# A change to a kernel

A Trainium2 kernel in raw Bass. Each change is traced through the code before it is run; then its result is given, and at the end why.

## The inputs

From the reference program:

~~~python
kernel_name = 'mk_vit_tower_cls_d1_tok_img1024_r4_d450f7'
~~~

The reference program's inputs, by name, type and shape:

~~~text
x: float32 [128, 3, 224, 224]
cls_tok: float32 [1, 1, 256]
L0_tok_W: float32 [256, 768]
L0_tok_b: float32 [256]
L0_attn_W_DQ: float32 [128, 16]
L0_attn_W_UQ: float32 [16, 128]
L0_attn_W_DKV: float32 [256, 16]
L0_attn_W_UKV: float32 [32, 256]
L0_attn_W_QR: float32 [64, 16]
L0_attn_W_KR: float32 [64, 16]
L0_attn_W_O: float32 [16, 16]
L0_attn_q_norm_w: float32 [16]
L0_attn_k_norm_w: float32 [16]
L0_ffn_cn_w1: float32 [256, 256]
L0_ffn_cn_b1: float32 [256]
L0_ffn_cn_w2: float32 [256, 128]
L0_ffn_cn_b2: float32 [128]
L0_ffn_cn_w3: float32 [128, 64]
L0_ffn_cn_b3: float32 [64]
L0_ffn_cn_w4: float32 [64, 1]
L0_ffn_cn_b4: float32 [1]
L0_ffn_gc_w1: float32 [256, 128]
L0_ffn_gc_b1: float32 [128]
L0_ffn_gc_w2: float32 [128, 64]
L0_ffn_gc_b2: float32 [64]
L0_ffn_gc_w3: float32 [64, 1]
L0_ffn_gc_b3: float32 [1]
L0_ffn_adaptive_range: float32 [1]
~~~

## The kernel

This version passes the check below. Parts that the changes do not touch are left out, as marked.

~~~python
from contextlib import ExitStack
import concourse.bass as bass
from concourse import mybir
F32 = mybir.dt.float32
BF16 = mybir.dt.bfloat16
F32R = mybir.dt.float32r
ALU = mybir.AluOpType
ACT = mybir.ActivationFunctionType
AX = mybir.AxisListType
P = 128
D = 256
FT = D // P
H = 16
HD = D // H
SLOT = 32
# ... lines 16 to 21 left out
Q, K, V, R = range(4)
def build(nc, a, out):
    B, _, KT, NP = a["x"].shape
    T = NP + 1
    TS = [P, T - P]
    T1 = TS[1]
    TE = T + T % 2
# ... lines 29 to 36 left out
    with ctx:
        def sb(name, shape, dt=F32):
            return ctx.enter_context(nc.sbuf_tensor(name, shape, dt))
        def sem(name):
            return ctx.enter_context(nc.semaphore(name))
        ps = ctx.enter_context(nc.psum_tensor("ps", [P, 8, 512], F32))
# ... lines 43 to 47 left out
        ident = sb("ident", [P, P])
        ident_b = sb("ident_b", [P, P], BF16)
        ident_r = sb("ident_r", [P, P], F32R)
        pair_sel = sb("pair_sel", [P, H // 2], F32R)
        parity = sb("parity", [P, 2])
        mask0 = sb("mask0", [P, 4, P], BF16)
        mask1 = sb("mask1", [P, 2, E1], BF16)
# ... lines 55 to 86 left out
        xb = sb("xb", [P, 2, KT, T])
        h = sb("h", [P, 4, 2, D])
        h1 = sb("h1", [P, 2, 2, D])
        st = sb("st", [P, 2, 6])
        mv = sb("mv", [P, 2, 2])
        ve = sb("ve", [P, 2, 1])
# ... lines 93 to 99 stand in the diff
        rs = sb("rs", [P, 2, 2 * H])
        xh = sb("xh", [P, 2, 2 * H])
        y2 = sb("y2", [P, 2, 2 * H])
        rms = sb("rms", [P, 2, 2 * H])
        mx = sb("mx", [P, 2, H])
        p0 = sb("p0", [P, 4, 4, T])
        p1 = sb("p1", [P, 4, 4, T1])
        ctxT = sb("ctxT", [P, HG, T])
        rden = sb("rden", [P, 2, H])
        att = sb("att", [P, 2, D])
        mv2 = sb("mv2", [P, 2, 4, 2])
        with ExitStack() as first:
            def sb0(name, shape, dt=F32):
                return first.enter_context(nc.sbuf_tensor(name, shape, dt))
# ... lines 114 to 120 stand in the diff
        hl = sb("hl", [P, 2, 2, 2, D])
        hk = sb("hk", [P, 2, 2, 2, D])
# ... lines 123 to 126 left out
        X = sb("X", [P, 2, 3, FT, N2])
# ... lines 128 to 134 left out
        a3 = sb("a3", [F3, 2, N2])
        th = sb("th", [P, 2, N2])
# ... lines 137 to 148 stand in the diff
        s_cv = sem("dve_constants")
        s_pw = sem("weight_products_ready")
        s_pwc = sem("weight_products_copied")
        x_loaded = [sem("x_loaded0"), sem("x_loaded1")]
        h1_stored = [sem("h1_stored0"), sem("h1_stored1")]
        tok_done = sem("tok_done")
        h_ready = sem("h_ready")
# ... lines 156 to 161 left out
        hnT_ready = sem("hnT_ready")
        qkv_done = sem("qkv_done")
        qkv_ready = sem("qkv_ready")
# ... lines 165 to 176 left out
        q2_ready = sem("q2_ready")
        k2_ready = sem("k2_ready")
        mxP_ready = sem("mxP_ready")
        k_ready = sem("k_ready")
        qk_transposed = sem("qk_transposed")
        qT_ready = sem("qT_ready")
        kT_ready = sem("kT_ready")
        qZ_loaded = sem("q_padded")
        kZ_loaded = [sem("k_padded_pairs0_3"), sem("k_padded_pairs4_7")]
        s_done = sem("scores_done")
        s_max = sem("scores_max")
        mx_transposed = sem("mx_transposed")
        t_done = sem("scoresT_done")
        e_done = sem("exp_done")
        m_done = sem("masked")
        pv_done = sem("pv_done")
        ctx0_ready = sem("ctx0_ready")
        ctx1_ready = sem("ctx1_ready")
        ctx_transposed = sem("ctx_transposed")
        rden_done = sem("rden_done")
        att_ready = sem("att_ready")
# ... lines 198 to 224 left out
        small_w = [
# ... lines 226 to 241 left out
            (gc_b1[:], a["gc_b1"].rearrange("(p o) -> p o", o=1)),
            (gc_b2[:], a["gc_b2"].rearrange("(p o) -> p o", o=1)),
            (gc_b3[:, 0:1], a["gc_b3"].partition_broadcast(P)),
            (ar[:], a["ar"].partition_broadcast(P)),
# ... lines 246 to 263 stand in the diff
        def _(sp):
            for dst, src in small_w:
                sp.dma_start(dst, src).then_inc(s_w, 16)
            sp.wait_ge(s_w, N_W - 16)
            sp.dma_start(tok_add[0:1, 0, :], a["cls"]).then_inc(s_w, 16)
            def load_x(m, par):
                sp.dma_start(xb[:, par, :, 1:T], a["x"][m]).then_inc(x_loaded[par], 16)
            def store_h1(m, par):
                sp.wait_ge(h1_ready, m * 2 + 1)
                sp.dma_start(h1_dram[m, 0:P, :], h1[:, par, 0, :]).then_inc(h1_stored[par], 16)
                sp.wait_ge(h1_ready, m * 2 + 2)
                sp.dma_start(h1_dram[m, P:T, :], h1[0:T1, par, 1, :]).then_inc(h1_stored[par], 16)
            load_x(0, 0)
            load_x(1, 1)
            sp.wait_ge(s_cv, 1)
            sp.wait_ge(s_pwc, 5)
            for n in range(8):
                sp.dma_start(w_qkv[HD * n:HD * n + HD, :, n, :], small[:, :, :]).then_inc(s_blk, 16)
            sp.wait_ge(s_cv, N_CV)
            def pad(dst, src, pairs_, s):
# ... lines 284 to 308 stand in the diff
                for t in range(2):
                    src = h1_dram[:, t * P:t * P + TS[t], :].rearrange("(g n) p d -> g p n d", n=2)
                    sp.dma_start(dst[0:TS[t], c, t, :, :], src[i * 2 + c]).then_inc(s[c], 16)
# ... lines 312 to 340 left out
        def _(pool):
# ... lines 342 to 368 left out
            def select(m, i):
                wait(e_done, m * 12 + 3 * i + 2)
                v = p0[:, i, :, 0:P]
                g.affine_select(out=v, in_=v, compare_op=ALU.is_ge, fill=0.0, base=0,
                                pattern=[[0, HG], [1, P]], channel_multiplier=-1).then_inc(m_done, 1)
                wait(e_done, m * 12 + 3 * i + 3)
                v = p1[:T1, i, :, :]
                g.affine_select(out=v, in_=v, compare_op=ALU.is_ge, fill=0.0, base=0,
                                pattern=[[0, HG], [1, T1]], channel_multiplier=-1).then_inc(m_done, 1)
            def residual(m, r):
                for t in range(2):
                    M = TS[t]
                    pool.wait_ge(att_ready, m * 2 + t + 1)
                    if later(m, 2):
# ... lines 383 to 404 stand in the diff
                pool.wait_ge(ve2_done[c], i + 1)
                g.tensor_tensor(rstd2[:, c, :], ve2[:, c, :], power[:, 0:4], ALU.pow).then_inc(rstd2_done[c], 1)
            with pool.Fori(0, PAIRS) as i:
# ... lines 408 to 410 left out
        def _(act):
            s = nc.scalar
# ... lines 413 to 419 stand in the diff
                                 ps[:, (b0, b1)[jj], 0:2 * TE].rearrange("p (a b) -> p a b", b=TE)[:, :, 0:T],
                                 ACT.Exp).then_inc(e_done, 1)
                act.wait_ge(t_done, m * 12 + 3 * i + 3)
                s.activation(p1[:T1, i, :, :], ps[:T1, b2, 0:4 * E1].rearrange("p (a b) -> p a b", b=E1)[:, :, 0:T1],
                             ACT.Exp).then_inc(e_done, 1)
            def hnT_copy(m, t):
                act.wait_ge(hnT_done, m * 2 + t + 1)
# ... lines 427 to 438 stand in the diff
                act.wait_ge(ss_ready, n)
                s.activation(ls[:M, t, :], ss[:M, t, :], ACT.Ln, bias=rms_eps[:M, 0:1], scale=1.0 / HD)\
# ... lines 441 to 495 stand in the diff
                    copy(X[:, c, 0, f, :], ps[:, 4 * c + f, 0:N2]).then_inc(x_ready[c], 1)
            def gnet(i, c, l):
                act.wait_ge(g_done[c], i * 3 + l + 1)
                if l == 0:
                    s.activation(ga1[:, c, :], ps[:G1, 4 * c + 3, 0:2], ACT.Gelu, bias=gc_b1[:, 0:1],
                                 scale=1.0 / T).then_inc(g_ready[c], 1)
# ... lines 502 to 563 left out
        def _(dve):
            v = nc.vector
            v.memset(w_qkv[:], 0.0).then_inc(s_cv, 1)
            v.memset(qkv[:], 0.0).then_inc(s_cv, 1)
            v.memset(xb[:, :, :, 0:1], 0.0).then_inc(s_cv, 1)
            v.memset(mxP[:].bitcast(F32), 0.0).then_inc(s_cv, 1)
            v.memset(qZ[:].bitcast(F32), 0.0).then_inc(s_cv, 1)
            v.memset(kZ[:].bitcast(F32), 0.0).then_inc(s_cv, 1)
            v.memset(q2[:].bitcast(F32), 0.0).then_inc(s_cv, 1)
            v.memset(k2[:].bitcast(F32), 0.0).then_inc(s_cv, 1)
            dve.wait_ge(s_cv, 2)
            v.memset(qkv[:, :, :, V, :, HD:HD + 1].rearrange("p a t h o -> p (a t) h o"), 1.0).then_inc(s_cv, 1)
            dve.wait_ge(s_w, N_W)
            v.tensor_scalar(wq_row[:], wq_row[:], float(HD) ** -0.5, None, ALU.mult).then_inc(s_cv, 1)
            dve.wait_ge(s_cv, 10)
            v.tensor_tensor(wk_row[:], wk_row[:], wq_row[:], ALU.mult).then_inc(s_cv, 1)
            dve.wait_ge(s_cp, 10)
            v.memset(mv2[:], 1.0).then_inc(s_cv, 1)
            v.tensor_copy(ident_b[:], ident[:]).then_inc(s_cv, 1)
            v.tensor_copy(ident_r[:], ident[:]).then_inc(s_cv, 1)
            v.tensor_tensor(pair_sel[:], ident[:, 0:H:2], ident[:, 1:H:2], ALU.add).then_inc(s_cv, 1)
            v.tensor_reduce(parity[:], ident[:, 0:H].rearrange("p (j c) -> p c j", c=2), AX.X, ALU.add).then_inc(s_cv, 1)
# ... lines 586 to 613 left out
            def hn_apply(m, par, t):
                M = TS[t]
                dve.wait_ge(rstd_done, m * 2 + t + 1)
                v.tensor_scalar(hn[:M, t, :], h[:M, par, t, :], mv[:M, t, 0:1], rstd[:M, t, :],
                                ALU.subtract, ALU.mult).then_inc(hn_ready, 1)
# ... lines 619 to 632 stand in the diff
                v.tensor_scalar(xh[:M, t, :], ss[:M, t, :], -0.5 / HD, -0.5 * RMS_EPS, ALU.mult, ALU.add)\
                 .then_inc(xh_ready, 1)
                dve.wait_ge(rs_ready, n)
                y = rs[:M, t, :]
                v.tensor_tensor(y2[:M, t, :], y, y, ALU.mult).then_inc(y2_ready, 1)
                dve.wait_ge(xh_ready, n)
                dve.wait_ge(y2_ready, n)
                v.tensor_tensor(y2[:M, t, :], y2[:M, t, :], xh[:M, t, :], ALU.mult).then_inc(y2x_ready, 1)
                dve.wait_ge(y2x_ready, n)
# ... lines 642 to 669 stand in the diff
                v.tensor_copy(ctxT[:, 2 * jj:2 * jj + 2, :], ps[:, W[jj], 0:N2].rearrange("p (a b) -> p a b", b=T))\
                 .then_inc(done, 1)
            def attend(m):
                for t in range(2):
                    M = TS[t]
                    c = ps[:M, CB[t], :].rearrange("p (h d) -> p h d", d=SLOT)
                    dve.wait_ge(ctx_transposed, m * 2 + t + 1)
                    v.reciprocal(rden[:M, t, :], c[:, :, HD]).then_inc(rden_done, 1)
                    dve.wait_ge(rden_done, m * 2 + t + 1)
                    if later(m, 1):
                        dve.wait_ge(h1_ready, m * 2 + t - 1)
                    r = rden[:M, t, :].rearrange("p (h o) -> p h o", o=1).to_broadcast([M, H, HD])
                    v.tensor_tensor(att[:M, t, :].rearrange("p (h d) -> p h d", d=HD), c[:, :, 0:HD], r,
# ... lines 683 to 733 stand in the diff
                    t, n = divmod(k, 2)
                    v.bn_stats(st2[:TS[t], c, k, :], hl[:TS[t], c, t, n, :]).then_inc(bn2_done[c], 1)
                dve.wait_ge(bn2_done[c], i * 4 + 4).then_inc(dve_waits, 1)
                for k in range(4):
                    M = TS[k // 2]
# ... lines 739 to 756 left out
            def update(i, c, cyc, first):
                n = i * CYCLES + cyc + 1
                old, new = X[:, c, state(cyc)], X[:, c, state(cyc + 1)]
# ... lines 760 to 823 left out
        def _(pe):
            t_ = nc.tensor
            pe.wait_ge(s_w, N_W)
            t_.matmul(ps[:HD, 0, 0:HD], wdq[:], wuqT[:], start=True, stop=True).then_inc(s_pw, 1)
            for c in range(2):
                mm = t_.matmul(ps[:HD, 1, 0:HD], wdkv[:, c, :], wukvT[:, c, 0:HD], start=c == 0, stop=c == 1)
            mm.then_inc(s_pw, 1)
            for c in range(2):
                mm = t_.matmul(ps[:HD, 2, 0:HD], wukvT[:, c, HD:2 * HD], wdkv[:, c, :], start=c == 0, stop=c == 1)
# ... lines 833 to 839 left out
            def tok(m, par, t, ks):
                M = TS[t]
                for k in ks:
                    mm = t_.matmul(ps[:M, W[t], 0:D], xb[:, par, k, t * P:t * P + M], w_tok[:, k, :],
                                   start=k == 0, stop=k == KT - 1)
                if KT - 1 in ks:
                    mm.then_inc(tok_done, 1)
# ... lines 847 to 853 stand in the diff
                pe.wait_ge(hn_ready, m * 2 + t + 1)
                for f in range(FT):
                    mm = t_.transpose(ps[:, HB[t], f * T + t * P:f * T + t * P + M],
                                      hn[:M, t, f * P:f * P + P], ident[:M, :M])
# ... lines 858 to 872 stand in the diff
                                   pair_sel[:, j:j + 1].to_broadcast([P, M]), mxP[:, :, queries],
                                   start=False, stop=last)
                    if last:
# ... lines 876 to 883 stand in the diff
                    products(*first[x_])
                if i == 0:
                    pe.wait_ge(mxP_ready, m * 2 + 2)
                for x_ in range(2):
                    less_max(*first[x_], True)
                if i > 1:
                    pe.wait_ge(e_done, n - 3)
                for x_ in range(2):
# ... lines 892 to 908 stand in the diff
                for j2 in range(2):
                    h = 2 * (2 * b + j2)
                    for t in range(2):
                        M = (P, E1)[t]
                        mm = t_.transpose(ps[:, banks[b], j2 * TE + t * P:j2 * TE + t * P + M].bitcast(F32R),
                                          x2[:M, t, h:h + 2, :, :].rearrange("p h s d -> p (h s d)"),
                                          ident_r[:M, :M])
                mm.then_inc(qk_transposed, 1)
            def ctx_transpose(m, t):
                M = TS[t]
                for j in range(4):
# ... lines 920 to 1042 stand in the diff
                    for k in range(4):
                        t, n = divmod(k, 2)
                        M = TS[t]
                        mm = t_.transpose(ps[:, 4 * c + f, n * T + t * P:n * T + t * P + M],
                                          hn2[:M, c, k, f * P:f * P + P], ident[:M, :M])
                    mm.then_inc(x_done[c], 1)
            def gnet(i, c, l):
                b = 4 * c + 3
                if l == 0:
                    pe.wait_ge(gsum_ready[c], i + 1)
                    for f in range(FT):
                        mm = t_.matmul(ps[:G1, b, 0:2], gc_w1[:, f, :], gsum[:, c, f, :], start=f == 0,
                                       stop=f == FT - 1)
                else:
                    pe.wait_ge(g_ready[c], i * 3 + l)
                    mm = t_.matmul(ps[:G2, b, 0:2], gc_w2[:], ga1[:, c, :], start=True, stop=True) if l == 1 else \
                        t_.matmul(ps[:, b, 0:2], gc_w3r[:], ga2[:, c, :], start=True, stop=True)
                mm.then_inc(g_done[c], 1)
            def layer(i, c, cyc, l, prev=True, nxt=True):
                n = (i * CYCLES + cyc) * 5
                last = cyc == CYCLES - 1
                if l == 0:
                    if last and nxt:
                        pe.wait_ge(x_ready[c], i * 2 + 4)
                    for f in range(FT):
# ... lines 1068 to 1071 left out
                        for mt in range(2):
                            mm = t_.matmul(ps[:, 4 * c + mt, 0:N2], cn_w1[:, f, mt * P:mt * P + P],
# ... lines 1074 to 1145 left out
def kernel(**inputs):
# ... lines 1147 to 1152 left out
    B, C, Hh, Ww = x.shape
    S = 16
    gh, gw = Hh // S, Ww // S
    KT = C * S * S // P
# ... lines 1157 to 1184 left out
~~~

## The check

Each version is built for the chip and then run in the instruction-level simulator with its race detector on. The run must end, and the outputs must be finite and agree with the reference within bounds. A version can fail by a data race, a semaphore race, a deadlock, NaN or inf, wrong values, a read of memory that it has not written, or a refusal by the build. The simulator fills memory that was never written with NaN and refuses most reads of bytes that still belong to an earlier tile.

## Change 1, to the kernel above

~~~diff
--- before.py
+++ after.py
@@ -93,7 +93,7 @@
         rstd = sb("rstd", [P, 2, 1])
         hn = sb("hn", [P, 2, D])
         hnT = sb("hnT", [P, FT, T])
-        qkv = sb("qkv", [P, 2, 2, 4, H, SLOT])
+        qkv = sb("qkv", [P, 4, 2, 4, H, HD + 1])
         sq = sb("sq", [P, 2, 2, H, HD])
         ss = sb("ss", [P, 2, 2 * H])
         ls = sb("ls", [P, 2, 2 * H])
@@ -114,7 +114,7 @@
             q2 = sb0("q2", [P, 2, H, 4, HD], F32R)
             k2 = sb0("k2", [P, 2, H, 4, HD], F32R)
             qT = sb0("qT", [P, H // 2, TE], F32R)
-            kT = sb0("kT", [P, H // 2, TE], F32R)
+            kT = sb0("kT", [P, 2, H // 2, TE], F32R)
             qZ = sb0("qZ", [P, 2, H // 2, TE], F32R)
             kZ = sb0("kZ", [P, 2, H // 2, TE], F32R)
             mxP = sb0("mxP", [P, 2, TE], F32R)
@@ -137,12 +137,13 @@
         base = sb("base", [P, 2, FT, N2])
         u0 = sb("u0", [P, 2, N2])
         u1 = sb("u1", [P, 2, N2])
-        SB, SA, TT, TK, W = (1, 2), 0, (3, 4), 5, (6, 7)
-        SETS = ((SB[0], SB[1], SA), (TT[0], TT[1], TK))
-        KB = (TT[0], TT[1], TK, SB[0])
-        QB = (SB[1], SA, TT[0], TT[1])
-        HB = (SB[1], SA)
-        CB = (TK, SB[0])
+        SETS = ((0, 1, 2), (3, 4, 5))
+        RING = (0, 1, 2, 3)
+        W = (6, 7)
+        KB, QB = (3, 4, 0, 1), (2, 3, 4, 5)
+        HB = (4, 5)
+        PB = ((4, 6), (7, 5))
+        MB, CB = 0, (1, 2)
         s_w = sem("weights_loaded")
         s_blk = sem("qkv_blocks_loaded")
         s_cp = sem("pool_constants")
@@ -246,18 +247,16 @@
         ]
         N_CV = 19
         N_W = 16 * (len(small_w) + 1)
-        def images(step):
-            step(-1, 3, False, False, True)
-            step(0, 0, False, True, True)
-            step(1, 1, True, True, True)
-            step(2, 2, True, True, True)
-        def more_images(eng, step):
-            with eng.Fori(0, (B - 4) // 4) as i:
+        def images(eng, step):
+            for n in range(-1, 7):
+                step(n, n % 4)
+            with eng.Fori(0, (B - 8) // 4) as i:
                 for r in range(4):
-                    step(i * 4 + 3 + r, (3 + r) % 4, True, True, True)
-            step(B - 1, 3, True, True, False)
-            step(B, 0, True, False, False)
-            step(B + 1, 1, False, False, False)
+                    step(i * 4 + 7 + r, (3 + r) % 4)
+            for n in range(B - 1, B + 3):
+                step(n, n % 4)
+        def there(m):
+            return not isinstance(m, int) or 0 <= m < B
         def later(m, n):
             return not isinstance(m, int) or m >= n
         @block.sync
@@ -284,25 +283,29 @@
                 for c in range(2):
                     rows = slice(c * P // 2, c * P // 2 + P // 2)
                     sp.dma_start(dst[rows, c, pairs_, :].bitcast(F32), src[rows, pairs_, :].bitcast(F32)).then_inc(s, 16)
-            def step(n, r, old, new, nxt):
-                par = r % 2
-                if later(n, 2):
-                    store_h1(n - 2, par)
-                if new:
+            def step(n, r):
+                par = 1 - r % 2
+                if there(n - 3):
+                    store_h1(n - 3, par)
+                if there(n - 1):
                     for half in range(2):
-                        sp.wait_ge(kT_ready, n * 4 + 2 * half + 2)
-                        pad(kZ, kT, slice(4 * half, 4 * half + 4), kZ_loaded[half])
-                    sp.wait_ge(qT_ready, n * 4 + 4)
+                        sp.wait_ge(kT_ready, n * 4 + 2 * half - 2)
+                        pad(kZ, kT[:, par], slice(4 * half, 4 * half + 4), kZ_loaded[half])
+                    if there(n - 2):
+                        sp.wait_ge(t_done, n * 12 - 12)
+                    else:
+                        sp.wait_ge(qT_ready, n * 4)
                     pad(qZ, qT, slice(0, H // 2), qZ_loaded)
-                if nxt and not (isinstance(n, int) and n + 3 >= B):
+                if there(n + 3):
                     sp.wait_ge(tok_done, n * 2 + 4)
-                    load_x(n + 3, 1 - par)
-            images(step)
+                    load_x(n + 3, par)
+            for n in range(-1, 3):
+                step(n, n % 4)
             with sp.Fori(0, (B - 8) // 4) as i:
                 for r in range(4):
-                    step(i * 4 + 3 + r, (3 + r) % 4, True, True, True)
-            for n in range(B - 5, B + 2):
-                step(n, n % 4, n <= B, n < B, n < B - 1)
+                    step(i * 4 + 3 + r, (3 + r) % 4)
+            for n in range(B - 5, B + 3):
+                step(n, n % 4)
             for par in range(2):
                 sp.wait_ge(h1_stored[par], 16 * B + 1)
             def load2(dst, i, c, s):
@@ -383,22 +386,22 @@
                         pool.wait_ge(h1_stored[r % 2], m * 16 - 16 * (r % 2) + 1)
                     g.tensor_tensor(h1[:M, r % 2, t, :], h[:M, r, t, :], att[:M, t, :], ALU.add)\
                      .then_inc(h1_ready, 1)
-            def step(n, r, old, new, nxt):
-                if later(n, 2):
-                    residual(n - 2, (r + 2) % 4)
-                if old:
-                    select(n - 1, 0)
-                    select(n - 1, 1)
-                if nxt:
+            def step(n, r):
+                if there(n - 3):
+                    residual(n - 3, (r + 1) % 4)
+                if there(n - 2):
+                    select(n - 2, 0)
+                    select(n - 2, 1)
+                if there(n + 1):
                     norm(n + 1, 0)
-                if old:
-                    select(n - 1, 2)
-                    select(n - 1, 3)
-                if nxt:
+                if there(n - 2):
+                    select(n - 2, 2)
+                if there(n + 1):
                     norm(n + 1, 1)
+                if there(n - 2):
+                    select(n - 2, 3)
             pool.wait_ge(s_w, N_W)
-            images(step)
-            more_images(pool, step)
+            images(pool, step)
             def norm2(i, c):
                 wait(mv2_ready[c], i * 4 + 4)
                 g.tensor_scalar(ve2[:, c, :], mv2[:, c, :, 1], LN_EPS, None, ALU.add).then_inc(ve2_done[c], 1)
@@ -413,7 +416,7 @@
             def copy(o, i_):
                 return s.activation(o, i_, ACT.Copy)
             def exps(m, i):
-                b0, b1, b2 = SETS[1 - i % 2]
+                b0, b1, b2 = SETS[i % 2]
                 for jj in range(2):
                     act.wait_ge(t_done, m * 12 + 3 * i + jj + 1)
                     s.activation(p0[:, i, 2 * jj:2 * jj + 2, :],
@@ -427,12 +430,12 @@
                 a, b = t * P, t * P + TS[t]
                 copy(hnT[:, :, a:b], ps[:, HB[t], 0:N2].rearrange("p (f n) -> p f n", f=FT)[:, :, a:b])\
                     .then_inc(hnT_ready, 1)
-            def qkv_copy(m, par, t, f):
-                M = TS[t]
-                bank = ps[:M, W[f], :].rearrange("p (s h d) -> p s h d", s=4, d=HD)
+            def qkv_copy(m, r, t, f):
+                M = TS[t]
+                bank = ps[:M, PB[t][f], :].rearrange("p (s h d) -> p s h d", s=4, d=HD)
                 act.wait_ge(qkv_done, m * 4 + 2 * t + f + 1)
                 s.activation(sq[:M, t, :, 8 * f:8 * f + 8, :], bank[:, Q:K + 1], ACT.Square).then_inc(sq_ready, 1)
-                copy(qkv[:M, par, t, :, 8 * f:8 * f + 8, 0:HD], bank).then_inc(qkv_ready, 1)
+                copy(qkv[:M, r, t, :, 8 * f:8 * f + 8, 0:HD], bank).then_inc(qkv_ready, 1)
             def rms(m, t):
                 M = TS[t]
                 n = m * 2 + t + 1
@@ -441,55 +444,57 @@
                  .then_inc(ls_ready, 1)
                 act.wait_ge(ls_ready, n)
                 s.activation(rs[:M, t, :], ls[:M, t, :], ACT.Exp, scale=-0.5).then_inc(rs_ready, 1)
-            def q_high_part(m, par, t):
+            def q_high_part(m, r, t):
                 M = TS[t]
                 act.wait_ge(qk_normed, m * 2 + t + 1)
-                x_ = qkv[:M, par, t, Q, :, 0:HD].rearrange("p h (o d) -> p h o d", o=1)
+                x_ = qkv[:M, r, t, Q, :, 0:HD].rearrange("p h (o d) -> p h o d", o=1)
                 copy(q2[:M, t, :, 0:3:2, :], x_.to_broadcast([M, H, 2, HD])).then_inc(q_high, 1)
-            def kT_copy(m, b):
+            def kT_copy(m, par, b):
                 act.wait_ge(qk_transposed, m * 8 + b + 1)
-                copy(kT[:, 2 * b:2 * b + 2, :], ps[:, KB[b], 0:2 * TE].rearrange("p (a b) -> p a b", b=TE))\
+                copy(kT[:, par, 2 * b:2 * b + 2, :], ps[:, KB[b], 0:2 * TE].rearrange("p (a b) -> p a b", b=TE))\
                     .then_inc(kT_ready, 1)
             def qT_copy(m, b):
                 act.wait_ge(qk_transposed, m * 8 + 4 + b + 1)
                 copy(qT[:, 2 * b:2 * b + 2, :], ps[:, QB[b], 0:2 * TE].rearrange("p (a b) -> p a b", b=TE))\
                     .then_inc(qT_ready, 1)
-            def step(n, r, old, new, nxt):
-                par = r % 2
-                if new:
-                    qkv_copy(n, par, 0, 0)
-                    qkv_copy(n, par, 0, 1)
-                    qkv_copy(n, par, 1, 0)
-                    qkv_copy(n, par, 1, 1)
-                if old:
-                    exps(n - 1, 0)
-                if new:
+            def step(n, r):
+                if there(n - 1):
+                    for b in range(4):
+                        kT_copy(n - 1, 1 - r % 2, b)
+                if there(n):
                     rms(n, 0)
-                if old:
-                    exps(n - 1, 1)
-                if new:
+                if there(n - 1):
+                    if there(n - 2):
+                        act.wait_ge(qZ_loaded, n * 32 - 32)
+                    qT_copy(n - 1, 0)
+                    qT_copy(n - 1, 1)
+                if there(n):
                     rms(n, 1)
-                if old:
-                    exps(n - 1, 2)
-                if new:
-                    q_high_part(n, par, 0)
-                if old:
-                    exps(n - 1, 3)
-                if new:
-                    q_high_part(n, par, 1)
-                    for b in range(4):
-                        kT_copy(n, b)
-                    for b in range(4):
-                        qT_copy(n, b)
-                if nxt:
+                if there(n - 1):
+                    qT_copy(n - 1, 2)
+                    qT_copy(n - 1, 3)
+                if there(n - 2):
+                    exps(n - 2, 0)
+                    exps(n - 2, 1)
+                if there(n):
+                    q_high_part(n, r, 0)
+                if there(n - 2):
+                    exps(n - 2, 2)
+                if there(n):
+                    q_high_part(n, r, 1)
+                if there(n - 2):
+                    exps(n - 2, 3)
+                if there(n + 1):
                     hnT_copy(n + 1, 0)
                     hnT_copy(n + 1, 1)
+                    for t in range(2):
+                        for f in range(2):
+                            qkv_copy(n + 1, (r + 1) % 4, t, f)
             s.add_instruction(mybir.InstLoadActFuncSet(name=nc.get_next_instruction_name(), ins=[], outs=[],
                                                        engine=s.engine, act_func_set_id=LN_EXP_SET))
             act.wait_ge(s_cv, N_CV)
             act.wait_ge(s_cp, 10)
-            images(step)
-            more_images(act, step)
+            images(act, step)
             def x_copy(i, c):
                 for f in range(FT):
                     act.wait_ge(x_done[c], i * 2 + f + 1)
@@ -619,14 +624,14 @@
             def mxT_copy(m):
                 dve.wait_ge(mx_transposed, m + 1)
                 for c in range(2):
-                    v.tensor_scalar(mxP[:H, c, 0:T], ps[:H, SA, 0:T], parity[:H, c:c + 1], None, ALU.mult)\
+                    v.tensor_scalar(mxP[:H, c, 0:T], ps[:H, MB, 0:T], parity[:H, c:c + 1], None, ALU.mult)\
                      .then_inc(mxP_ready, 1)
             def rms_sum(m, t):
                 M = TS[t]
                 dve.wait_ge(sq_ready, m * 4 + 2 * t + 2)
                 v.tensor_reduce(ss[:M, t, :], sq[:M, t].rearrange("p s h d -> p (s h) d"), AX.X, ALU.add)\
                  .then_inc(ss_ready, 1)
-            def rms_mul(m, par, t):
+            def rms_mul(m, r_, t):
                 M = TS[t]
                 n = m * 2 + t + 1
                 dve.wait_ge(ss_ready, n)
@@ -642,28 +647,30 @@
                 v.scalar_tensor_tensor(rms[:M, t, :], y2[:M, t, :], 1.5, y, ALU.add, ALU.mult)\
                  .then_inc(rms_ready, 1)
                 dve.wait_ge(rms_ready, n)
-                qk = qkv[:M, par, t, Q:K + 1, :, 0:HD]
+                qk = qkv[:M, r_, t, Q:K + 1, :, 0:HD]
                 r = rms[:M, t, :].rearrange("p (s h o) -> p s h o", s=2, o=1).to_broadcast([M, 2, H, HD])
                 v.tensor_tensor(qk, qk, r, ALU.mult).then_inc(qk_normed, 1)
-            def k_sum(m, par, t):
+            def k_sum(m, r, t):
                 M = TS[t]
                 n = m * 2 + t + 1
                 dve.wait_ge(qk_normed, n)
-                k = qkv[:M, par, t, K, :, 0:HD]
+                k = qkv[:M, r, t, K, :, 0:HD]
                 wk = wk_row[:M, :].rearrange("p (o d) -> p o d", o=1).to_broadcast([M, H, HD])
                 v.tensor_tensor(k, k, wk, ALU.mult).then_inc(kw_done, 1)
                 dve.wait_ge(kw_done, n)
-                v.tensor_tensor(k, k, qkv[:M, par, t, R, :, 0:HD], ALU.add).then_inc(k_ready, 1)
+                v.tensor_tensor(k, k, qkv[:M, r, t, R, :, 0:HD], ALU.add).then_inc(k_ready, 1)
                 dve.wait_ge(k_ready, n)
+                if t == 0 and there(m - 1):
+                    dve.wait_ge(qk_transposed, m * 8 - 4)
                 k4 = k.rearrange("p h (o d) -> p h o d", o=1).to_broadcast([M, H, 2, HD])
                 v.tensor_copy(k2[:M, t, :, 0:2, :], k4).then_inc(k_high, 1)
                 dve.wait_ge(k_high, n)
                 v.tensor_tensor(k2[:M, t, :, 2, :], k, k2[:M, t, :, 0, :].bitcast(F32), ALU.subtract)\
                  .then_inc(k2_ready, 1)
-            def q_low_part(m, par, t):
+            def q_low_part(m, r, t):
                 M = TS[t]
                 dve.wait_ge(q_high, m * 2 + t + 1)
-                v.tensor_tensor(q2[:M, t, :, 1, :], qkv[:M, par, t, Q, :, 0:HD], q2[:M, t, :, 0, :].bitcast(F32),
+                v.tensor_tensor(q2[:M, t, :, 1, :], qkv[:M, r, t, Q, :, 0:HD], q2[:M, t, :, 0, :].bitcast(F32),
                                 ALU.subtract).then_inc(q2_ready, 1)
             def ctx_copy(m, jj, done):
                 dve.wait_ge(pv_done, m * 2 + jj + 1)
@@ -683,51 +690,54 @@
                                     ALU.mult).then_inc(att_ready, 1)
             def maxima(m, i):
                 n = m * 12 + 3 * i
-                b0, b1, b2 = SETS[i % 2]
+                b0, b1, b2 = (RING[(3 * i + u) % 4] for u in range(3))
                 dve.wait_ge(s_done, n + 1)
-                v.tensor_reduce(mx[:, 0, 4 * i:4 * i + 4], ps[:, b2, :].rearrange("p (a b) -> p a b", b=P),
+                v.tensor_reduce(mx[:, 0, 4 * i:4 * i + 4], ps[:, b0, :].rearrange("p (a b) -> p a b", b=P),
                                 AX.X, ALU.max, negate=True).then_inc(s_max, 1)
-                for jj in range(2):
+                for jj, b in enumerate((b1, b2)):
                     dve.wait_ge(s_done, n + 2 + jj)
                     v.tensor_reduce(mx[:T1, 1, 4 * i + 2 * jj:4 * i + 2 * jj + 2],
-                                    ps[:T1, (b0, b1)[jj], 0:2 * TE].rearrange("p (a b) -> p a b", b=TE),
+                                    ps[:T1, b, 0:2 * TE].rearrange("p (a b) -> p a b", b=TE),
                                     AX.X, ALU.max, negate=True).then_inc(s_max, 1)
-            def step(n, r, old, new, nxt):
-                par, xr = r % 2, (r + 1) % 4
-                if later(n, 2):
-                    attend(n - 2)
-                if old:
-                    for i in range(4):
-                        maxima(n - 1, i)
-                    mxT_copy(n - 1)
-                if new:
+            def step(n, r):
+                xr = (r + 1) % 4
+                if there(n - 3):
+                    attend(n - 3)
+                if there(n):
                     rms_sum(n, 0)
                     rms_sum(n, 1)
-                if nxt:
+                    rms_mul(n, r, 0)
+                    k_sum(n, r, 0)
+                if there(n + 1):
                     embed(n + 1, xr, 0)
                     stats(n + 1, xr, 0)
-                if new:
-                    rms_mul(n, par, 0)
-                    k_sum(n, par, 0)
-                    rms_mul(n, par, 1)
-                    k_sum(n, par, 1)
-                if nxt:
+                if there(n):
+                    rms_mul(n, r, 1)
+                    k_sum(n, r, 1)
+                if there(n + 1):
                     hn_apply(n + 1, xr, 0)
-                if new:
-                    q_low_part(n, par, 0)
-                if nxt:
+                if there(n):
+                    q_low_part(n, r, 0)
+                if there(n + 1):
                     embed(n + 1, xr, 1)
                     stats(n + 1, xr, 1)
-                if new:
-                    q_low_part(n, par, 1)
-                if old:
-                    ctx_copy(n - 1, 0, ctx0_ready)
-                if nxt:
+                if there(n):
+                    q_low_part(n, r, 1)
+                if there(n - 1):
+                    maxima(n - 1, 0)
+                if there(n + 1):
                     hn_apply(n + 1, xr, 1)
-                if old:
-                    ctx_copy(n - 1, 1, ctx1_ready)
-            images(step)
-            more_images(dve, step)
+                if there(n - 2):
+                    ctx_copy(n - 2, 0, ctx0_ready)
+                if there(n - 1):
+                    maxima(n - 1, 1)
+                if there(n - 2):
+                    ctx_copy(n - 2, 1, ctx1_ready)
+                if there(n - 1):
+                    maxima(n - 1, 2)
+                    maxima(n - 1, 3)
+                    mxT_copy(n - 1)
+            images(dve, step)
             def stats2(i, c):
                 dve.wait_ge(hl_loaded[c], i * 32 + 32)
                 for k in range(4):
@@ -847,7 +857,7 @@
             def mx_transpose(m):
                 for t in range(2):
                     M = TS[t]
-                    mm = t_.transpose(ps[:H, SA, t * P:t * P + M], mx[:M, t, :], ident[:M, :M])
+                    mm = t_.transpose(ps[:H, MB, t * P:t * P + M], mx[:M, t, :], ident[:M, :M])
                 mm.then_inc(mx_transposed, 1)
             def hn_transpose(m, t):
                 M = TS[t]
@@ -858,15 +868,15 @@
                 mm.then_inc(hnT_done, 1)
             def project(m, t, f):
                 M = TS[t]
-                t_.matmul(ps[:M, W[f], :], hnT[:, f, t * P:t * P + M],
+                t_.matmul(ps[:M, PB[t][f], :], hnT[:, f, t * P:t * P + M],
                           w_qkv[:].rearrange("p s h d -> p (s h d)"), start=True, stop=True).then_inc(qkv_done, 1)
-            def scoresT(m, i):
+            def scoresT(m, par, i):
                 n = m * 12 + 3 * i
-                b0, b1, b2 = SETS[1 - i % 2]
+                b0, b1, b2 = SETS[i % 2]
                 def products(b, x_, j, keys, queries):
                     M, N = keys.stop - keys.start, queries.stop - queries.start
                     t_.matmul(ps[:M, b, x_ * 2 * N:x_ * 2 * N + 2 * N].rearrange("p (a b) -> p a b", b=N),
-                              kT[:, j, keys], qZ[:, :, j, queries], start=x_ == 0, stop=False)
+                              kT[:, par, j, keys], qZ[:, :, j, queries], start=x_ == 0, stop=False)
                 def less_max(b, x_, j, keys, queries, last):
                     M, N = keys.stop - keys.start, queries.stop - queries.start
                     mm = t_.matmul(ps[:M, b, x_ * 2 * N:x_ * 2 * N + 2 * N].rearrange("p (a b) -> p a b", b=N),
@@ -876,8 +886,6 @@
                         mm.then_inc(t_done, 1)
                 first = [(b, 0, 2 * i + x_, slice(0, P), slice(0, TE)) for x_, b in enumerate((b0, b1))]
                 second = [(b2, x_, 2 * i + x_, slice(P, T), slice(P, TE)) for x_ in range(2)]
-                if i == 0:
-                    pe.wait_ge(qZ_loaded, m * 32 + 32)
                 for x_ in range(2):
                     if i > 1:
                         pe.wait_ge(e_done, n - 5 + x_)
@@ -892,17 +900,17 @@
                     products(*second[x_])
                 for x_ in range(2):
                     less_max(*second[x_], x_ == 1)
-            def pv(m, par, jj):
+            def pv(m, r, jj):
                 pe.wait_ge(m_done, m * 8 + 4 * jj + 4)
                 for j2 in range(2):
                     j = 2 * jj + j2
                     for i in range(4):
                         t_.matmul(ps[SLOT * i:SLOT * i + HD + 1, W[jj], j2 * T:j2 * T + T],
-                                  qkv[:, par, 0, V, 4 * j + i, 0:HD + 1], p0[:, j, i, :], start=True, stop=False,
+                                  qkv[:, r, 0, V, 4 * j + i, :], p0[:, j, i, :], start=True, stop=False,
                                   tile_position=(0, SLOT * i))
                     for i in range(4):
                         mm = t_.matmul(ps[SLOT * i:SLOT * i + HD + 1, W[jj], j2 * T + P:j2 * T + T],
-                                       qkv[:T1, par, 1, V, 4 * j + i, 0:HD + 1], p1[:T1, j, i, :], start=False, stop=True,
+                                       qkv[:T1, r, 1, V, 4 * j + i, :], p1[:T1, j, i, :], start=False, stop=True,
                                        tile_position=(0, SLOT * i))
                 mm.then_inc(pv_done, 1)
             def qk_transpose(x2, banks, b):
@@ -920,123 +928,133 @@
                     mm = t_.transpose(ps[:M, CB[t], j * P:j * P + P], ctxT[:, j, t * P:t * P + M], ident[:, :])
                 mm.then_inc(ctx_transposed, 1)
             def scores(m, i):
-                n = m * 12 + 3 * i
-                b0, b1, b2 = SETS[i % 2]
-                if i > 1:
-                    pe.wait_ge(s_max, n - 5)
-                for x_ in range(2):
-                    j = 2 * i + x_
-                    t_.matmul(ps[:, b2, x_ * 2 * P:x_ * 2 * P + 2 * P].rearrange("p (a b) -> p a b", b=P),
-                              qT[:, j, 0:P], kZ[:, :, j, 0:P], start=x_ == 0, stop=False)
-                t_.matmul(ps[:, b2, :], ident_b[:], mask0[:].rearrange("p a b -> p (a b)"), start=False, stop=True)\
-                  .then_inc(s_done, 1)
-                for jj, b in enumerate((b0, b1)):
-                    if i > 1:
-                        pe.wait_ge(s_max, n - 4 + jj)
-                    bank = ps[:T1, b, 0:2 * TE].rearrange("p (a b) -> p a b", b=TE)
-                    j = 2 * i + jj
-                    t_.matmul(bank, qT[:, j, P:T], kZ[:, :, j, :], start=True, stop=False)
-                    t_.matmul(bank[:, :, P:TE], ident_b[:T1, :T1], mask1[:T1], start=False, stop=True)\
-                      .then_inc(s_done, 1)
-            def step(n, r, old, new, nxt):
-                o, x, par, xpar = n - 1, n + 1, r % 2, 1 - r % 2
+                for u in range(3):
+                    use = 3 * i + u
+                    b = RING[use % 4]
+                    if use >= 4:
+                        pe.wait_ge(s_max, m * 12 + use - 3)
+                    if u == 0:
+                        for x_ in range(2):
+                            j = 2 * i + x_
+                            t_.matmul(ps[:, b, x_ * 2 * P:x_ * 2 * P + 2 * P].rearrange("p (a b) -> p a b", b=P),
+                                      qT[:, j, 0:P], kZ[:, :, j, 0:P], start=x_ == 0, stop=False)
+                        t_.matmul(ps[:, b, :], ident_b[:], mask0[:].rearrange("p a b -> p (a b)"),
+                                  start=False, stop=True).then_inc(s_done, 1)
+                    else:
+                        j = 2 * i + u - 1
+                        bank = ps[:T1, b, 0:2 * TE].rearrange("p (a b) -> p a b", b=TE)
+                        t_.matmul(bank, qT[:, j, P:T], kZ[:, :, j, :], start=True, stop=False)
+                        t_.matmul(bank[:, :, P:TE], ident_b[:T1, :T1], mask1[:T1], start=False, stop=True)\
+                          .then_inc(s_done, 1)
+            def step(n, r):
+                m, o, x = n - 1, n - 2, n + 1
+                xpar = 1 - r % 2
                 def embed_part(t, part):
-                    tok(x, xpar, t, (2 * part, 2 * part + 1))
-                if new:
-                    if isinstance(n, int) and n == 0:
-                        pe.wait_ge(s_blk, 128)
-                    pe.wait_ge(hnT_ready, n * 2 + 1)
-                    project(n, 0, 0)
-                    project(n, 0, 1)
-                    pe.wait_ge(hnT_ready, n * 2 + 2)
-                if old:
-                    if later(n, 2):
-                        pe.wait_ge(att_ready, n * 2 - 2)
+                    if there(x):
+                        if part == 0:
+                            if t == 0:
+                                pe.wait_ge(x_loaded[xpar], x * 8 + 16 - 8 * xpar)
+                            if there(n):
+                                pe.wait_ge(qkv_ready, n * 4 + 2 + t)
+                        tok(x, xpar, t, (2 * part, 2 * part + 1))
+                if there(m):
+                    pe.wait_ge(k2_ready, n * 2)
+                    qk_transpose(k2, KB, 0)
+                    if there(n):
+                        pe.wait_ge(qkv_ready, n * 4 + 1)
+                    qk_transpose(k2, KB, 1)
+                embed_part(0, 0)
+                if there(m):
+                    if there(o):
+                        pe.wait_ge(mxP_ready, n * 2 - 2)
+                    qk_transpose(k2, KB, 2)
+                    if there(n - 3):
+                        pe.wait_ge(att_ready, n * 2 - 4)
+                    qk_transpose(k2, KB, 3)
+                elif there(n - 3):
+                    pe.wait_ge(att_ready, n * 2 - 4)
+                embed_part(0, 1)
+                if there(m):
+                    pe.wait_ge(q2_ready, n * 2)
+                    qk_transpose(q2, QB, 0)
+                    pe.wait_ge(kT_ready, n * 4 - 3)
+                    qk_transpose(q2, QB, 1)
+                embed_part(0, 2)
+                if there(m):
+                    pe.wait_ge(kT_ready, n * 4 - 2)
+                    qk_transpose(q2, QB, 2)
+                    if there(n):
+                        pe.wait_ge(qkv_ready, n * 4 + 4)
+                    qk_transpose(q2, QB, 3)
+                elif there(n):
+                    pe.wait_ge(qkv_ready, n * 4 + 4)
+                if there(o):
+                    if there(m):
+                        pe.wait_ge(kT_ready, n * 4)
+                        pe.wait_ge(qT_ready, n * 4 - 3)
+                    pe.wait_ge(qZ_loaded, n * 32 - 32)
+                    scoresT(o, r % 2, 0)
+                embed_part(1, 0)
+                if there(o):
+                    if there(m):
+                        pe.wait_ge(qT_ready, n * 4)
+                    scoresT(o, r % 2, 1)
+                embed_part(1, 1)
+                if there(o):
+                    scoresT(o, r % 2, 2)
+                embed_part(1, 2)
+                if there(o):
+                    scoresT(o, r % 2, 3)
+                if there(m):
+                    if there(o):
+                        pe.wait_ge(e_done, n * 12 - 15)
                     pe.wait_ge(qT_ready, n * 4)
                     pe.wait_ge(kZ_loaded[0], n * 32)
-                    scores(o, 0)
-                    scores(o, 1)
-                if new:
-                    pe.wait_ge(qkv_ready, n * 4 + 1)
-                    project(n, 1, 0)
-                if old:
+                    scores(m, 0)
+                if there(o):
+                    pe.wait_ge(e_done, n * 12 - 12)
+                if there(x):
+                    hn_transpose(x, 0)
+                if there(m):
+                    scores(m, 1)
+                if there(o):
+                    if there(x):
+                        pe.wait_ge(h_ready, x * 2 + 1)
+                    pv(o, (r + 2) % 4, 0)
+                if there(x):
+                    hn_transpose(x, 1)
+                if there(o):
+                    if there(x):
+                        pe.wait_ge(h_ready, x * 2 + 2)
+                    pv(o, (r + 2) % 4, 1)
+                if there(m):
                     pe.wait_ge(kZ_loaded[1], n * 32)
-                    scores(o, 2)
-                if new:
-                    pe.wait_ge(qkv_ready, n * 4 + 2)
-                    project(n, 1, 1)
-                if old:
-                    scores(o, 3)
-                if nxt:
-                    pe.wait_ge(x_loaded[xpar], x * 8 + 16 - 8 * xpar)
-                    if new:
-                        pe.wait_ge(qkv_ready, n * 4 + 3)
-                    embed_part(0, 0)
-                if old:
+                    scores(m, 2)
+                if there(x):
+                    if isinstance(n, int) and n == -1:
+                        pe.wait_ge(s_blk, 128)
+                    pe.wait_ge(hnT_ready, x * 2 + 1)
+                    project(x, 0, 0)
+                    if there(o):
+                        pe.wait_ge(ctx0_ready, n - 1)
+                    project(x, 0, 1)
+                if there(m):
+                    scores(m, 3)
+                if there(x):
+                    pe.wait_ge(hnT_ready, x * 2 + 2)
+                    if there(o):
+                        pe.wait_ge(ctx1_ready, n - 1)
+                    project(x, 1, 0)
+                    project(x, 1, 1)
+                if there(m):
                     pe.wait_ge(s_max, n * 12)
-                    mx_transpose(o)
-                if nxt:
-                    embed_part(0, 1)
-                if old:
-                    scoresT(o, 0)
-                if nxt:
-                    embed_part(0, 2)
-                if old:
-                    scoresT(o, 1)
-                if nxt:
-                    if new:
-                        pe.wait_ge(qkv_ready, n * 4 + 4)
-                    embed_part(1, 0)
-                if old:
-                    scoresT(o, 2)
-                if nxt:
-                    embed_part(1, 1)
-                if old:
-                    scoresT(o, 3)
-                if nxt:
-                    embed_part(1, 2)
-                if new:
-                    pe.wait_ge(k2_ready, n * 2 + 2)
-                    if old:
-                        pe.wait_ge(e_done, n * 12 - 3)
-                    qk_transpose(k2, KB, 0)
-                    qk_transpose(k2, KB, 1)
-                    qk_transpose(k2, KB, 2)
-                    if old:
-                        pe.wait_ge(e_done, n * 12)
-                    qk_transpose(k2, KB, 3)
-                if old:
-                    if nxt:
-                        pe.wait_ge(h_ready, x * 2 + 1)
-                    elif new:
-                        pe.wait_ge(qkv_ready, n * 4 + 4)
-                    pv(o, xpar, 0)
-                if new:
-                    pe.wait_ge(q2_ready, n * 2 + 2)
-                    qk_transpose(q2, QB, 0)
-                    qk_transpose(q2, QB, 1)
-                if old:
-                    if nxt:
-                        pe.wait_ge(h_ready, x * 2 + 2)
-                    pv(o, xpar, 1)
-                if new:
-                    pe.wait_ge(kT_ready, n * 4 + 2)
-                    qk_transpose(q2, QB, 2)
-                    qk_transpose(q2, QB, 3)
-                if nxt:
-                    if new:
-                        pe.wait_ge(qT_ready, n * 4 + 2)
-                    hn_transpose(x, 0)
-                    hn_transpose(x, 1)
-                if old:
-                    if new:
-                        pe.wait_ge(kT_ready, n * 4 + 4)
-                    pe.wait_ge(ctx0_ready, n)
-                    pe.wait_ge(ctx1_ready, n)
+                    mx_transpose(m)
+                if there(o):
+                    pe.wait_ge(ctx0_ready, n - 1)
+                    pe.wait_ge(ctx1_ready, n - 1)
                     ctx_transpose(o, 0)
                     ctx_transpose(o, 1)
-            images(step)
-            more_images(pe, step)
+            images(pe, step)
             def x_transpose(i, c):
                 pe.wait_ge(hn2_ready[c], i * 4 + 4)
                 for f in range(FT):
~~~

### Trace

1. The diff, hunk by hunk.
 - `qkv` goes from [P,2,2,4,H,32] to [P,4,2,4,H,17]; `kT` gains a second slot.
 - The bank map becomes `SETS`, `RING`, `PB`, `KB`, `QB`, `HB`, `MB`, `CB`.
 - `images`/`there` replace the flag-driven steps. Attention is one step deeper: scores for n-1, scoresT and pv for n-2, residual for n-3.
 - SP, Pool, Act, DVE and PE steps are rewritten with new waits. `h` stays [P,4,2,D].

2. Trip counts. `images` runs -1..6, then 7..B-2 in the loop, then B-1..B+2. SP runs -1..2, then 3..B-6, then B-5..B+2. Both cover -1..B+2 once, and `n % 4` agrees with `(3 + r) % 4`.

3. Space. `qkv` goes from 32768 to 34816 bytes per partition. With TE = 198 (if NP is 196), `kT` adds 6336 bytes. The total cannot be formed, since many tensors are left out. The ones-column memset merges (a t) with strides 2·4·16·17 and 4·16·17, which is regular.

4. Does `qkv` slot reuse hold? `qkv_copy(n + 1, (r + 1) % 4, ...)` overwrites image n-3. It waits on `qkv_done` from project(n+1), which PE issues in step n, after pv(n-3) in step n-1. `(r + 2) % 4` is the slot of n-2, which pv reads. Slots agree.

5. `kT`: image n-1 goes to slot `1 - r % 2`, and scoresT reads n-2 at `r % 2`. The overwritten image n-3 was read by scoresT in PE step n-1, ahead of the transposes that `kT_copy` awaits. `k2` is rewritten only after `qk_transposed, m * 8 - 4`, the four K transposes of the previous image.

6. `qT` and `qZ`: `act.wait_ge(qZ_loaded, n * 32 - 32)` keeps qT until image n-2 is padded. SP pads qZ for n-1 after `t_done, n * 12 - 12`, when scoresT(n-2) has finished. That scoresT needs qZ of n-2, padded a step earlier, so there is no cycle. At n = 1 the else branch waits `qT_ready, 4`, image 0 complete.

7. Banks in step n.
 - Bank 4 (KB[1]) waits `qkv_ready, n * 4 + 1`; bank 0 waits mxP_ready of n-2; bank 1 waits att_ready of n-3.
 - QB reuses 3 and 4 after kT_ready n·4-3 and n·4-2, and bank 5 after qkv_ready n·4+4.
 - tok into 6 and 7 waits qkv_ready n·4+2 and n·4+3, matching PB[0][1] and PB[1][0].
 - scores use 0 waits e_done n·12-15 = (n-2)·12+9, so banks 0 to 2 are free. Use 4 waits s_max m·12+1, the reader of use 0.
 - project(x,0,1) and (x,1,0) wait ctx0 and ctx1.
 - At B+1 the mxP_ready wait is skipped before bank 0 products, but `att_ready, n * 2 - 4` comes from attend(B-2), queued on DVE after mxT_copy(B-1). Its reciprocal and multiply must complete for that count.

8. Deadlock: can PE and DVE block each other mid-step? DVE rms_mul(n,0) needs Act rms(n,0) after four kT copies, which PE feeds first. embed(n+1,0) needs tok, fed without DVE results of this step except att_ready, which DVE gives first. maxima(0) precedes hn_apply(n+1,1); PE issues scores 0 before hn_transpose(x,1). ctx_copy 0 and maxima 1 follow in an order PE can serve. Pool's select(n-2,3) comes after norm(n+1,1), and pv(o,1) waits for it after hn_transpose(x,1). No cycle found.

9. `h` has four slots. DVE step n calls `embed(n + 1, xr, 0)` with xr = (r+1)%4, the slot of image n-3. Pool step n calls `residual(n - 3, (r + 1) % 4)`, which reads `h[:M, r, t, :]` in that slot. In the earlier version residual took n-2, so image n-3 had already been added in the preceding step, and attend(n-2) waited `h1_ready` for n-3 before the embed.

10. What orders them now? attend(n-3) waits `h1_ready, m * 2 + t - 1` with m = n-3, which is residual n-4 only. Concrete trip n = 3: attend(0) waits on no h1_ready, since `later(0, 1)` is false. DVE raises att_ready to 1 and 2, then runs rms_sum(3), rms_mul(3,0), k_sum(3,0), and embed(4, 0, 0) into slot 0. Pool's residual(0, 0) starts at att_ready 1 and reads slot 0, t = 0.

11. Indirect paths.
 - rstd_done from norm(4,0) follows the residual on Pool, but DVE first waits for it in hn_apply(4,0), after embed(4,0).
 - m_done reaches PE only at pv, later than tok(4,0).
 - SP's store of image 0 takes h1_ready, but the kZ and qZ loads after it are used later; Act waits only on the qZ load of the previous step.
 - tok(4,0) waits att_ready, qkv_ready, k2_ready, q2_ready, kT_ready, mxP_ready and x_loaded, the last loaded before this step's store. None implies h1_ready 1.
 So no printed edge runs from residual(n-3, t=0) to embed(n+1, 0). The Trainium skill's architecture page says engines have their own streams and meet only through semaphores, so a typically earlier Pool add gives no order.

12. The body of embed is left out and unchanged. Under the former schedule attend supplied this order, so embed needed no h1_ready wait; one there would close the gap, but none is printed.

13. Weighing: the bank and slot work holds, and no deadlock is seen. By the printed edges alone, the shared `h` slot has no order between its read and write from n = 3 in every later step where n+1 < B. The forecast is a data race on `h`; the remaining doubt is the unseen embed body and the SBUF total.

Verdict before the run: it fails with a data race (chance of passing: 35 in 100).

### Result

The version read memory that it had not written, or went out of bounds.

~~~text
RuntimeError: Attempt to read data for psum tensor ps (id: 1) accessed memory that's partially uninitialized
~~~

## Trying a fix

The message says that a read of `ps` covers partly unwritten PSUM; it names no bank. `ctx_copy` reads all 128 partitions of `W[jj]`, columns 0 to `N2`, but `pv` writes only `HD + 1` = 17 of every 32 partitions. Formerly `project(m, 0, f)` had filled both banks of `W`. The new `PB = ((4, 6), (7, 5))` gives bank 7 only `project(m, 1, 0)`, with M = T1, and `tok` for t = 1 has T1 rows too. Partitions 81 to 95 and 113 to 127 of bank 7 stay unwritten. The repair puts both t = 0 projections into banks 6 and 7, as the kernel did before; T1-row outputs go to 4 and 5, whose later readers need only written rows. Bank waits must follow. Steps 9 to 11 also hold: `embed` needs `h1_ready` for image n-3, and its body is left out.

~~~diff
--- before.py
+++ after.py
@@ -143,5 +143,5 @@
         KB, QB = (3, 4, 0, 1), (2, 3, 4, 5)
         HB = (4, 5)
-        PB = ((4, 6), (7, 5))
+        PB = ((6, 7), (4, 5))
         MB, CB = 0, (1, 2)
         s_w = sem("weights_loaded")
@@ -710,4 +710,6 @@
                     k_sum(n, r, 0)
                 if there(n + 1):
+                    if there(n - 3):
+                        dve.wait_ge(h1_ready, n * 2 - 4)
                     embed(n + 1, xr, 0)
                     stats(n + 1, xr, 0)
@@ -962,5 +964,5 @@
                     qk_transpose(k2, KB, 0)
                     if there(n):
-                        pe.wait_ge(qkv_ready, n * 4 + 1)
+                        pe.wait_ge(qkv_ready, n * 4 + 3)
                     qk_transpose(k2, KB, 1)
                 embed_part(0, 0)
@@ -1035,14 +1037,14 @@
                         pe.wait_ge(s_blk, 128)
                     pe.wait_ge(hnT_ready, x * 2 + 1)
-                    project(x, 0, 0)
                     if there(o):
                         pe.wait_ge(ctx0_ready, n - 1)
+                    project(x, 0, 0)
+                    pe.wait_ge(hnT_ready, x * 2 + 2)
+                    if there(o):
+                        pe.wait_ge(ctx1_ready, n - 1)
                     project(x, 0, 1)
                 if there(m):
                     scores(m, 3)
                 if there(x):
-                    pe.wait_ge(hnT_ready, x * 2 + 2)
-                    if there(o):
-                        pe.wait_ge(ctx1_ready, n - 1)
                     project(x, 1, 0)
                     project(x, 1, 1)
~~~

Image 0's t = 0 projections write all 128 partitions and 512 columns of banks 6 and 7 before the first `pv`. Bank 4 is now released by the third `qkv_copy`, hence n*4+3. Waiting for `ctx1_ready` before `scores(m, 3)` forms no cycle, since DVE's `ctx_copy` 1 needs only `pv` 1 and `maxima` 1. The `h1_ready` wait follows `attend(n - 3)`, which feeds that residual. Hidden bodies and other races remain the risk, but a pass is likelier than not. Chance of passing: 77 in 100.

The patched version passed the check.

The run confirms that the `PB` swap with its moved waits removes the unwritten read; it was not run on a chip. The patch cures that fault and moves order with the banks: `project(x, 0, 0)` now waits for `ctx0_ready` and `project(x, 0, 1)` for `ctx1_ready`, as their new banks 6 and 7 need. The `h1_ready` wait guesses at `embed`'s left-out body, was not tested alone and may be superfluous. "needs only `pv` 1 and `maxima` 1" is false: `ctx_copy` 0 and `hn_apply(n + 1, xr, 1)` also precede it. PE has issued its part of what these need before that wait, so no cycle follows. By the check's rule a full write of bank 7 before the first `pv` should serve too.

## Why change 1 failed

The rule is the check's: a version can fail by a read of memory that it has not written. Before the change, the sparse rows of `pv` were protected by earlier full writes to the same banks, since t = 0 has M = 128. After it, bank 6 kept such a writer and bank 7 did not. In the printed image steps the only read of bank 7 on all 128 partitions is that of `ctx_copy` with `jj` = 1, first for image 0.

On a chip (not run) PSUM keeps the previous kernel's data. `attend` discards the unused columns, but whether a leftover NaN spreads through `ctx_transpose` is not settled by the pages.

The trace in hindsight. Step 7 matched its waits to the banks rightly but stopped short. It followed who releases each bank and never which partitions are written, so step 13's "bank and slot work holds" is false. `PB[t][f]` was used only to match waits to banks; it had to be read with M = `TS[t]` beside the unchanged `ps[:, W[jj], 0:N2]`.

Steps 9 to 13 forecast a race on `h`. The absence of a printed edge is correctly observed, but step 13 made it the verdict although step 12 left `embed`'s body open. The failing run reports no such race, but that says little: `ctx_copy` with `jj` = 1 for image 0 stands in step 2, before the forecast's first step, n = 3. The patched version adds the `h1_ready` wait together with the bank change. Neither run shows that the race was there; an ordering in the unprinted body remains possible.

To carry over. When a change gives a PSUM bank to other writers, compare the partitions and columns each new writer covers with every later read of that bank, especially where a sparse write relied on an earlier full one.
